# Pool-engine ordering in the mixture-of-experts setup: blanking memsets, iota, and the two selector copies to bf16

A Trainium2 kernel in raw Bass, reviewed for correctness before it was run.

## The reference

~~~python
import numpy as np
import jax
import jax.numpy as jnp
def _softmax(x, axis=-1):
    return jax.nn.softmax(x, axis=axis)
def _gelu(x):
    return jax.nn.gelu(x, approximate=True)
def _silu(x):
    return jax.nn.silu(x)
def _sigmoid(x):
    return jax.nn.sigmoid(x)
def _layernorm(x, axis=-1, eps=1e-05):
    m = jnp.mean(x, axis=axis, keepdims=True)
    v = jnp.var(x, axis=axis, keepdims=True)
    return (x - m) / jnp.sqrt(v + eps)
def _scatter_add(tgt, idx, src, axis=0):
    return tgt.at[idx].add(src)
def _segment_sum(src, seg, n):
    return jax.ops.segment_sum(src, seg, n)
kernel_name = 'mk_early_fusion_d2_tok_img256_r4_ecc6dc'
def setup_inputs(seed: int=0):
    np.random.seed(seed)
    _w = jnp.asarray
    def _rec_inputs():
        import jax
        import jax.numpy as jnp
        _rk = jax.random.key(seed)
        x = 7.22013e-05 + 1.00017 * jax.random.normal(jax.random.fold_in(_rk, 1), (8, 1, 1024, 64), jnp.float32)
        txt = 10 + 10 * jax.random.normal(jax.random.fold_in(_rk, 2), (8, 32, 64), jnp.float32)
        return (x, txt)
    x, txt = _rec_inputs()
    def _L0_tok_setup():
        import jax, jax.numpy as jnp
        import numpy as np
        T, D_IN, D_INT, D_OUT, B = (1024, 64, 64, 64, 8)
        key = jax.random.key(seed)
        ks = jax.random.split(key, 12)
        s_in = 1.0 / np.sqrt(D_IN)
        s_int = 1.0 / np.sqrt(D_INT)
        return {'x_batched': jax.random.normal(ks[0], (B, 1, T, D_IN), dtype=jnp.float32), 'd_gamma_batched': jax.random.uniform(ks[1], (T, T), dtype=jnp.float32), 'Wq': jax.random.uniform(ks[2], (D_IN, D_INT), jnp.float32, -s_in, s_in), 'bq': jax.random.uniform(ks[3], (D_INT,), jnp.float32, -s_in, s_in), 'Wk': jax.random.uniform(ks[4], (D_IN, D_INT), jnp.float32, -s_in, s_in), 'bk': jax.random.uniform(ks[5], (D_INT,), jnp.float32, -s_in, s_in), 'Wv': jax.random.uniform(ks[6], (D_IN, D_INT), jnp.float32, -s_in, s_in), 'bv': jax.random.uniform(ks[7], (D_INT,), jnp.float32, -s_in, s_in), 'Wo': jax.random.uniform(ks[8], (D_INT, D_OUT), jnp.float32, -s_int, s_int), 'bo': jax.random.uniform(ks[9], (D_OUT,), jnp.float32, -s_int, s_int), 'prelu_a': jnp.float32(0.25)}
    _L0_tok_all = _L0_tok_setup()
    _L0_tok_in = {k: v for k, v in _L0_tok_all.items() if k in ('d_gamma_batched', 'Wq', 'bq', 'Wk', 'bk', 'Wv', 'bv', 'Wo', 'bo', 'prelu_a')}
    del _L0_tok_all
    def _L0_attn_setup():
        import jax, jax.numpy as jnp
        import numpy as np
        B, N, C, H = (1024, 64, 64, 8)
        key = jax.random.key(seed)
        ks = jax.random.split(key, 6)
        return {'x': jax.random.normal(ks[0], (B, N, C), dtype=jnp.float32), 'qkv_w': jax.random.normal(ks[1], (C, 3 * C), dtype=jnp.float32) * 0.02, 'qkv_b': jax.random.normal(ks[2], (3 * C,), dtype=jnp.float32) * 0.02, 'proj_w': jax.random.normal(ks[3], (C, C), dtype=jnp.float32) * 0.02, 'proj_b': jax.random.normal(ks[4], (C,), dtype=jnp.float32) * 0.02, 'rpb_table': jax.random.normal(ks[5], (2 * N - 1, H), dtype=jnp.float32) * 0.02}
    _L0_attn_all = _L0_attn_setup()
    _L0_attn_in = {k: v for k, v in _L0_attn_all.items() if k in ('qkv_w', 'qkv_b', 'proj_w', 'proj_b', 'rpb_table')}
    del _L0_attn_all
    def _L0_ffn_setup():
        import jax, jax.numpy as jnp
        import numpy as np
        B, S, H, F, E, K = (8, 1024, 64, 128, 16, 2)
        EPS = 1e-05
        key = jax.random.key(seed)
        ks = jax.random.split(key, 9)
        sc = 0.02
        return {'x': jax.random.normal(ks[0], (B, S, H), dtype=jnp.float32), 'gate_w': jax.random.normal(ks[1], (H, E), dtype=jnp.float32) * sc, 'gate_b': jnp.zeros((E,), dtype=jnp.float32), 'w1': jax.random.normal(ks[2], (E, H, F), dtype=jnp.float32) * sc, 'b1': jnp.zeros((E, F), dtype=jnp.float32), 'w2': jax.random.normal(ks[3], (E, F, H), dtype=jnp.float32) * sc, 'b2': jnp.zeros((E, H), dtype=jnp.float32), 'gamma': jnp.ones((H,), dtype=jnp.float32), 'beta': jnp.zeros((H,), dtype=jnp.float32)}
    _L0_ffn_all = _L0_ffn_setup()
    _L0_ffn_in = {k: v for k, v in _L0_ffn_all.items() if k in ('gate_w', 'gate_b', 'w1', 'b1', 'w2', 'b2', 'gamma', 'beta')}
    del _L0_ffn_all
    def _L1_attn_setup():
        import jax, jax.numpy as jnp
        import numpy as np
        NUM_HEADS = 8
        key = jax.random.key(seed)
        ks = jax.random.split(key, 5)
        B, N, C = (8, 4096, 64)
        x = jax.random.normal(ks[0], (B, N, C), dtype=jnp.float32)
        Wq = jax.random.normal(ks[1], (C, C), dtype=jnp.float32) * 0.02
        Wkv = jax.random.normal(ks[2], (2 * C, C), dtype=jnp.float32) * 0.02
        Wproj = jax.random.normal(ks[3], (C, C), dtype=jnp.float32) * 0.02
        bproj = jnp.zeros((C,), dtype=jnp.float32)
        return {'x': x, 'Wq': Wq, 'Wkv': Wkv, 'Wproj': Wproj, 'bproj': bproj}
    _L1_attn_all = _L1_attn_setup()
    _L1_attn_in = {k: v for k, v in _L1_attn_all.items() if k in ('Wq', 'Wkv', 'Wproj', 'bproj')}
    del _L1_attn_all
    def _L1_ffn_setup():
        import jax, jax.numpy as jnp
        import numpy as np
        B, T, C = (64, 96, 64)
        NH, NKV = (4, 2)
        HD = C // NH
        NREP = NH // NKV
        NE, TOPK = (8, 2)
        HID = int(8 / 3 * C)
        EPS_RMS = 1e-06
        def _rope_tables(t_len):
            inv_freq = 1.0 / 10000.0 ** (np.arange(0, HD, 2, dtype=np.float32) / HD)
            t = np.arange(t_len, dtype=np.float32)
            freqs = np.outer(t, inv_freq)
            emb = np.concatenate([freqs, freqs], axis=-1)
            return (jnp.asarray(np.cos(emb)), jnp.asarray(np.sin(emb)))
        def _rotate_half(x):
            h = x.shape[-1] // 2
            return jnp.concatenate([-x[..., h:], x[..., :h]], axis=-1)
        def _rmsnorm(v, w):
            return v * jax.lax.rsqrt(jnp.mean(v * v, axis=-1, keepdims=True) + EPS_RMS) * w
        key = jax.random.key(seed)
        ks = jax.random.split(key, 10)
        s = lambda k, shape: jax.random.normal(k, shape, jnp.float32) * 0.02
        return {'x': jax.random.normal(ks[0], (B, T, C), jnp.float32), 'ln1_w': jnp.ones((C,), jnp.float32), 'ln2_w': jnp.ones((C,), jnp.float32), 'wq': s(ks[1], (NH * HD, C)), 'wk': s(ks[2], (NKV * HD, C)), 'wv': s(ks[3], (NKV * HD, C)), 'wo': s(ks[4], (C, C)), 'router_w': s(ks[5], (NE, C)), 'w1': s(ks[6], (NE, HID, C)), 'w2': s(ks[7], (NE, C, HID)), 'w3': s(ks[8], (NE, HID, C))}
    _L1_ffn_all = _L1_ffn_setup()
    _L1_ffn_in = {k: v for k, v in _L1_ffn_all.items() if k in ('ln1_w', 'ln2_w', 'wq', 'wk', 'wv', 'wo', 'router_w', 'w1', 'w2', 'w3')}
    del _L1_ffn_all
    return {'x': x, 'txt': txt, 'L0_tok_d_gamma_batched': _L0_tok_in['d_gamma_batched'], 'L0_tok_Wq': _L0_tok_in['Wq'], 'L0_tok_bq': _L0_tok_in['bq'], 'L0_tok_Wk': _L0_tok_in['Wk'], 'L0_tok_bk': _L0_tok_in['bk'], 'L0_tok_Wv': _L0_tok_in['Wv'], 'L0_tok_bv': _L0_tok_in['bv'], 'L0_tok_Wo': _L0_tok_in['Wo'], 'L0_tok_bo': _L0_tok_in['bo'], 'L0_tok_prelu_a': _L0_tok_in['prelu_a'], 'L0_attn_qkv_w': _L0_attn_in['qkv_w'], 'L0_attn_qkv_b': _L0_attn_in['qkv_b'], 'L0_attn_proj_w': _L0_attn_in['proj_w'], 'L0_attn_proj_b': _L0_attn_in['proj_b'], 'L0_attn_rpb_table': _L0_attn_in['rpb_table'], 'L0_ffn_gate_w': _L0_ffn_in['gate_w'], 'L0_ffn_gate_b': _L0_ffn_in['gate_b'], 'L0_ffn_w1': _L0_ffn_in['w1'], 'L0_ffn_b1': _L0_ffn_in['b1'], 'L0_ffn_w2': _L0_ffn_in['w2'], 'L0_ffn_b2': _L0_ffn_in['b2'], 'L0_ffn_gamma': _L0_ffn_in['gamma'], 'L0_ffn_beta': _L0_ffn_in['beta'], 'L1_attn_Wq': _L1_attn_in['Wq'], 'L1_attn_Wkv': _L1_attn_in['Wkv'], 'L1_attn_Wproj': _L1_attn_in['Wproj'], 'L1_attn_bproj': _L1_attn_in['bproj'], 'L1_ffn_ln1_w': _L1_ffn_in['ln1_w'], 'L1_ffn_ln2_w': _L1_ffn_in['ln2_w'], 'L1_ffn_wq': _L1_ffn_in['wq'], 'L1_ffn_wk': _L1_ffn_in['wk'], 'L1_ffn_wv': _L1_ffn_in['wv'], 'L1_ffn_wo': _L1_ffn_in['wo'], 'L1_ffn_router_w': _L1_ffn_in['router_w'], 'L1_ffn_w1': _L1_ffn_in['w1'], 'L1_ffn_w2': _L1_ffn_in['w2'], 'L1_ffn_w3': _L1_ffn_in['w3']}
def reference(x, txt, L0_tok_d_gamma_batched, L0_tok_Wq, L0_tok_bq, L0_tok_Wk, L0_tok_bk, L0_tok_Wv, L0_tok_bv, L0_tok_Wo, L0_tok_bo, L0_tok_prelu_a, L0_attn_qkv_w, L0_attn_qkv_b, L0_attn_proj_w, L0_attn_proj_b, L0_attn_rpb_table, L0_ffn_gate_w, L0_ffn_gate_b, L0_ffn_w1, L0_ffn_b1, L0_ffn_w2, L0_ffn_b2, L0_ffn_gamma, L0_ffn_beta, L1_attn_Wq, L1_attn_Wkv, L1_attn_Wproj, L1_attn_bproj, L1_ffn_ln1_w, L1_ffn_ln2_w, L1_ffn_wq, L1_ffn_wk, L1_ffn_wv, L1_ffn_wo, L1_ffn_router_w, L1_ffn_w1, L1_ffn_w2, L1_ffn_w3):
    import jax
    import jax.numpy as jnp
    def _L0_tok_ref(x_batched, d_gamma_batched, Wq, bq, Wk, bk, Wv, bv, Wo, bo, prelu_a):
        import jax, jax.numpy as jnp
        import numpy as np
        T, D_IN, D_INT, D_OUT, B = (1024, 64, 64, 64, 8)
        x = x_batched.reshape(x_batched.shape[0], T, D_IN)
        q = x @ Wq + bq
        k = x @ Wk + bk
        v = x @ Wv + bv
        scores = jnp.einsum('btd,bsd->bts', q, k)
        retained = jnp.einsum('bts,bsd->btd', d_gamma_batched * scores, v)
        y = retained @ Wo + bo
        out = jnp.where(y >= 0, y, prelu_a * y)
        return out
    def _L0_attn_ref(x, qkv_w, qkv_b, proj_w, proj_b, rpb_table):
        import jax, jax.numpy as jnp
        import numpy as np
        B, N, C, H = (1024, 64, 64, 8)
        Bw, Nw, Cd = x.shape
        nh = rpb_table.shape[1]
        dh = Cd // nh
        scale = dh ** (-0.5)
        qkv = (x @ qkv_w + qkv_b).reshape(Bw, Nw, 3, nh, dh)
        q, k, v = (qkv[:, :, 0], qkv[:, :, 1], qkv[:, :, 2])
        attn = jnp.einsum('bnhd,bmhd->bhnm', q * scale, k)
        coords = jnp.arange(Nw)
        rel_idx = coords[:, None] - coords[None, :] + (Nw - 1)
        bias = jnp.transpose(rpb_table[rel_idx], (2, 0, 1))
        attn = jax.nn.softmax(attn + bias[None], axis=-1)
        out = jnp.einsum('bhnm,bmhd->bnhd', attn, v).reshape(Bw, Nw, Cd)
        return out @ proj_w + proj_b
    def _L0_ffn_ref(x, gate_w, gate_b, w1, b1, w2, b2, gamma, beta):
        import jax, jax.numpy as jnp
        import numpy as np
        B, S, H, F, E, K = (8, 1024, 64, 128, 16, 2)
        EPS = 1e-05
        gate_logits = x @ gate_w + gate_b
        topk_vals, topk_idx = jax.lax.top_k(gate_logits, K)
        topk_w = jax.nn.softmax(topk_vals, axis=-1)
        h = jax.nn.relu(jnp.einsum('bsh,ehf->bsef', x, w1) + b1)
        expert_out = jnp.einsum('bsef,efh->bseh', h, w2) + b2
        sel = jnp.take_along_axis(expert_out, topk_idx[:, :, :, None], axis=2)
        moe = jnp.sum(topk_w[..., None] * sel, axis=2)
        y = x + moe
        mu = jnp.mean(y, axis=-1, keepdims=True)
        var = jnp.var(y, axis=-1, keepdims=True)
        return (y - mu) / jnp.sqrt(var + EPS) * gamma + beta
    def _L1_attn_ref(x, Wq, Wkv, Wproj, bproj):
        import jax, jax.numpy as jnp
        import numpy as np
        NUM_HEADS = 8
        B, N, C = x.shape
        h = NUM_HEADS
        d = C // h
        q = jnp.einsum('bnc,oc->bno', x, Wq).reshape(B, N, h, d).transpose(0, 2, 1, 3)
        kv = jnp.einsum('bnc,oc->bno', x, Wkv).reshape(B, N, 2, h, d)
        k = kv[:, :, 0].transpose(0, 2, 1, 3)
        v = kv[:, :, 1].transpose(0, 2, 1, 3)
        q = jax.nn.elu(q) + 1.0
        k = jax.nn.elu(k) + 1.0
        k_sum = k.sum(axis=2)
        D_inv = 1.0 / jnp.maximum(jnp.einsum('bhnd,bhd->bhn', q, k_sum), 1e-06)
        context = jnp.einsum('bhnd,bhne->bhde', k, v)
        attn = jnp.einsum('bhnd,bhde->bhne', q, context) * D_inv[..., None]
        out = attn.transpose(0, 2, 1, 3).reshape(B, N, C)
        out = jnp.einsum('bnc,oc->bno', out, Wproj) + bproj
        return out
    def _L1_ffn_ref(x, ln1_w, ln2_w, wq, wk, wv, wo, router_w, w1, w2, w3):
        import jax, jax.numpy as jnp
        import numpy as np
        B, T, C = (64, 96, 64)
        NH, NKV = (4, 2)
        HD = C // NH
        NREP = NH // NKV
        NE, TOPK = (8, 2)
        HID = int(8 / 3 * C)
        EPS_RMS = 1e-06
        def _rope_tables(t_len):
            inv_freq = 1.0 / 10000.0 ** (np.arange(0, HD, 2, dtype=np.float32) / HD)
            t = np.arange(t_len, dtype=np.float32)
            freqs = np.outer(t, inv_freq)
            emb = np.concatenate([freqs, freqs], axis=-1)
            return (jnp.asarray(np.cos(emb)), jnp.asarray(np.sin(emb)))
        def _rotate_half(x):
            h = x.shape[-1] // 2
            return jnp.concatenate([-x[..., h:], x[..., :h]], axis=-1)
        def _rmsnorm(v, w):
            return v * jax.lax.rsqrt(jnp.mean(v * v, axis=-1, keepdims=True) + EPS_RMS) * w
        Bx, Tx, Cx = x.shape
        h = _rmsnorm(x, ln1_w)
        q = (h @ wq.T).reshape(Bx, Tx, NH, HD).transpose(0, 2, 1, 3)
        k = (h @ wk.T).reshape(Bx, Tx, NKV, HD).transpose(0, 2, 1, 3)
        v = (h @ wv.T).reshape(Bx, Tx, NKV, HD).transpose(0, 2, 1, 3)
        cos, sin = _rope_tables(Tx)
        cos, sin = (cos[None, None], sin[None, None])
        q = q * cos + _rotate_half(q) * sin
        k = k * cos + _rotate_half(k) * sin
        k = jnp.repeat(k, NREP, axis=1)
        v = jnp.repeat(v, NREP, axis=1)
        scores = jnp.einsum('bhtd,bhsd->bhts', q, k) / jnp.sqrt(jnp.float32(HD))
        causal = jnp.tril(jnp.ones((Tx, Tx), dtype=bool))
        scores = jnp.where(causal[None, None], scores, jnp.float32(-1e+30))
        att = jax.nn.softmax(scores, axis=-1)
        y = jnp.einsum('bhts,bhsd->bhtd', att, v).transpose(0, 2, 1, 3).reshape(Bx, Tx, Cx)
        x = x + y @ wo.T
        flat = _rmsnorm(x, ln2_w).reshape(-1, Cx)
        probs = jax.nn.softmax(flat @ router_w.T, axis=-1)
        tp, ti = jax.lax.top_k(probs, TOPK)
        tp = tp / (jnp.sum(tp, axis=-1, keepdims=True) + 1e-09)
        weights = jnp.sum(tp[..., None] * jax.nn.one_hot(ti, NE, dtype=flat.dtype), axis=1)
        out = jnp.zeros_like(flat)
        for e in range(NE):
            hh = jax.nn.silu(flat @ w1[e].T) * (flat @ w3[e].T)
            out = out + weights[:, e:e + 1] * (hh @ w2[e].T)
        return x + out.reshape(Bx, Tx, Cx)
    h = _L0_tok_ref(x, L0_tok_d_gamma_batched, L0_tok_Wq, L0_tok_bq, L0_tok_Wk, L0_tok_bk, L0_tok_Wv, L0_tok_bv, L0_tok_Wo, L0_tok_bo, L0_tok_prelu_a)
    h = jnp.concatenate([h, txt], axis=1)
    h = h + _L0_attn_ref(_layernorm(h, axis=-1), L0_attn_qkv_w, L0_attn_qkv_b, L0_attn_proj_w, L0_attn_proj_b, L0_attn_rpb_table)
    h = h + _L0_ffn_ref(_layernorm(h, axis=-1), L0_ffn_gate_w, L0_ffn_gate_b, L0_ffn_w1, L0_ffn_b1, L0_ffn_w2, L0_ffn_b2, L0_ffn_gamma, L0_ffn_beta)
    h = h + _L1_attn_ref(_layernorm(h, axis=-1), L1_attn_Wq, L1_attn_Wkv, L1_attn_Wproj, L1_attn_bproj)
    h = h + _L1_ffn_ref(_layernorm(h, axis=-1), L1_ffn_ln1_w, L1_ffn_ln2_w, L1_ffn_wq, L1_ffn_wk, L1_ffn_wv, L1_ffn_wo, L1_ffn_router_w, L1_ffn_w1, L1_ffn_w2, L1_ffn_w3)
    return h
_drawn_inputs = setup_inputs
def setup_inputs(seed=0):
    import zlib
    import numpy as np
    out = dict(_drawn_inputs(seed))
    spreads = {'L0_ffn_gate_b': (0.0, 2.0),
     'L0_ffn_b1': (0.0, 2.0),
     'L0_ffn_b2': (0.0, 2.0),
     'L0_ffn_gamma': (1.0, 0.6),
     'L0_ffn_beta': (0.0, 2.0),
     'L1_attn_bproj': (0.0, 2.0),
     'L1_ffn_ln1_w': (1.0, 0.6),
     'L1_ffn_ln2_w': (1.0, 0.6)}
    factors = {'L0_tok_bo': 35.101,
     'L0_attn_qkv_w': 23.052,
     'L0_attn_qkv_b': 53.407,
     'L0_attn_proj_w': 22.632,
     'L0_attn_proj_b': 64.0,
     'L0_attn_rpb_table': 64.0,
     'L0_ffn_gate_w': 8.0,
     'L0_ffn_w1': 8.0,
     'L0_ffn_w2': 8.0,
     'L1_attn_Wq': 64.0,
     'L1_attn_Wkv': 56.743,
     'L1_attn_Wproj': 57.811,
     'L1_ffn_wq': 8.0,
     'L1_ffn_wk': 8.0,
     'L1_ffn_wv': 8.0,
     'L1_ffn_wo': 8.0,
     'L1_ffn_router_w': 8.0,
     'L1_ffn_w1': 8.0,
     'L1_ffn_w2': 8.0,
     'L1_ffn_w3': 8.0}
    for name, (base, spread) in spreads.items():
        noise = np.random.default_rng([zlib.crc32(name.encode()), seed]).standard_normal(out[name].shape)
        drawn = base * np.exp(spread * noise) if base else spread * noise
        out[name] = jnp.asarray(drawn.astype(out[name].dtype))
    for name, factor in factors.items():
        out[name] = (out[name] * factor).astype(out[name].dtype)
    return out
~~~

## The kernel before

This version failed with a data race:

~~~text
RaceCondition: Serialization hazard (Pool instruction with Q7 core 4 writing SBUF partitions 64-79 then Pool instruction with Q7 core 0 writing SBUF partitions 64-79): the earlier instruction is Pool instruction #233 and engine Pool is only synchronized with Pool instructions through #232 when the current instruction issues; two Q7 cores both reading, or both writing, the same 16 SBUF partitions at the same time can corrupt data and hang the Pool engine (seen on trn2 hardware). Make the Pool engine wait for the earlier instruction's completion before it issues the current one.
Earlier instruction:
I-12028 :  PL Iota out=[dt.float32@mo0_iota_set:[[16, 128], [1, 16]]] pattern=[[1, 16]] base=0 channel_multiplier=0  update:S[mo0_iota_set]++1
Current instruction:
I-12031 :  PL TensorCopy out=[dt.bfloat16@mo0_sel_set+131072:[[2048, 48], [1, 2048]]] in=[dt.float32@mo0_sone_set+131072:[[2048, 48], [1, 2048]]]  update:S[mo0_sel_made]++1
~~~

Parts that the change does not touch are left out, as marked.

~~~python
from contextlib import ExitStack
import numpy as np
import concourse.bass as bass
from concourse import mybir
F32 = mybir.dt.float32
BF16 = mybir.dt.bfloat16
U32 = mybir.dt.uint32
ALU = mybir.AluOpType
ACT = mybir.ActivationFunctionType
AX = mybir.AxisListType
P = 128
B = 8
TX = 1024
TT = 32
N = TX + TT
C = 64
NT = 9
FULL = 8
NPAD = NT * P
BANK = 512
TH = N // 3
LN_EPS = 1e-5
RMS_EPS = 1e-6
class Names:
    def __init__(self, nc, ctx, stage):
        self.nc, self.ctx, self.stage = nc, ctx, stage
    def sb(self, name, shape, dt=F32):
        return self.ctx.enter_context(self.nc.sbuf_tensor(f"{self.stage}_{name}", shape, dt))
    def sems(self, *names):
        made = [self.ctx.enter_context(self.nc.semaphore(f"{self.stage}_{n}")) for n in names]
        self.ctx.callback(self.clear, made)
        return made
    def pool_dma(self, const, n):
        return [const["ctx"].enter_context(self.nc.semaphore(f"{self.stage}_pool_dma{i}")) for i in range(n)]
# ... lines 35 to 75 left out
def token_mix(nc, a, const, ps, h_out):
    nt = FULL
    NS = 2 * nt
    V0 = 4 * C
    place = {"activate": 1, "y_turn": 2, "x_turn": 3, "qk": 5, "v": 9, "rest": 7, "stack": 10}
    ACC, SIDE = (2, 3), (5, 6, 7)
    QK_BANK, V_BANK = (7, 5, 6, 7), 5
    with ExitStack() as ctx:
# ... lines 84 to 121 left out
        S = dict(zip(names, nm.sems(*names)))
# ... lines 123 to 132 left out
        NW = 16 * 12
# ... lines 134 to 385 left out
def heads_prep(nc, a, const, ps, h_in, qt_d, kt_d, v_d, vt_d):
    H, D = 8, 8
    R = 64
    with ExitStack() as ctx:
# ... lines 390 to 418 left out
        NB = 5
# ... lines 420 to 651 left out
MASKED = -1e30
# ... lines 653 to 670 left out
def attend(nc, a, const, ps, stage, causal, qt_d, kt_d, v_d, vt_d, o_d, corner=None):
    U = 4
    PPB = kt_d.shape[1]
    pairs = B * PPB
    RM = 96 if causal else 0
    MR = 8
    D = 16 if causal else 8
    DV = D + 1
    groups, maxes = third_groups(causal), max_chunks(causal)
    NG, NC, NM = len(groups), sum(len(g) for _, g in groups), len(maxes)
    RING, MRING = 8, 3
# ... lines 682 to 686 left out
    with ExitStack() as ctx:
        nm = Names(nc, ctx, stage)
        QW = 2 if causal else 1
# ... lines 690 to 714 left out
        IT = pairs // U
        NL = 16 * (4 if causal else 5)
        QT = 3
        AHEAD = 3 * round(NM * 0.28 / 3)
        BETWEEN = AHEAD // 3
# ... lines 720 to 1004 left out
def project(nc, a, const, ps, stage, heads, D, o_d, w_in_d, bias_d, res_d, h_out, least=None):
    NO = o_d.shape[1]
    DV = D + 1
    HR = heads * DV
    with ExitStack() as ctx:
# ... lines 1010 to 1031 left out
        S = dict(zip(names, nm.sems(*names)))
# ... lines 1033 to 1036 left out
        SPAN = [(0, 7), (7, 8), (8, 9)]
        res_b = res_d.rearrange("(b n) c -> b n c", n=N)
        out_b = h_out.rearrange("(b n) c -> b n c", n=N)
        NW = 16 * (3 if bias_d is not None else 2)
# ... lines 1041 to 1201 left out
                    dve.tensor_tensor(att[0:n, t0:t1, :].rearrange("p t (h d) -> p (t h) d", d=D), got[:, :, 0:D],
                                      rden[0:n, t0:t1, :].rearrange("p t h -> p (t h)").unsqueeze(2)
                                      .broadcast_to([n, (t1 - t0) * heads, D]), ALU.mult).then_inc(S["att_made"], 1)
            def back(b, par):
                dve.wait_ge(S["y_mm"], b + 1)
                if bias_d is not None:
                    dve.wait_ge(S["resb_made"], b + 1)
                    more = resb[:, :, :]
                else:
                    arrived(dve, res_in, b, par)
                    arrived(dve, tail_in, b, par)
                    more = res[:, par, :, :]
                at_least(dve, S["stored"], b * 32)
                dve.tensor_tensor(hn[:, 0:FULL, :], ps[:, 5, :].rearrange("p (t c) -> p t c", c=C), more[:, 0:FULL, :],
                                  ALU.add).then_inc(S["hn_made"], 1)
                dve.tensor_tensor(hn[0:TT, FULL, :], ps[0:TT, 6, 0:C], more[0:TT, FULL, :], ALU.add).then_inc(S["hn_made"], 1)
            def step(b, par, first, last):
                if not last:
                    add_parts(b + 1, 1 - par)
                    front(b + 1, 1 - par)
                if not first:
                    back(b - 1, 1 - par)
            dve.wait_ge(S["wa_made"], 1)
            dve.tensor_tensor(wr[:, :], wf[:, :], wA[:, :], ALU.subtract).then_inc(S["wr_made"], 1)
            dve.wait_ge(S["wb_made"], 1)
            dve.tensor_tensor(wC[C:P, :], wr[C:P, :], wB[C:P, :], ALU.subtract).then_inc(S["wc_made"], 1)
            dve.wait_ge(S["tail_set"], 3)
            add_parts(0, 0)
            front(0, 0)
            by_two(dve, step)
            back(B - 1, (B - 1) % 2)
MT = 6
MN = MT * P
MK = B * N // MN
EN = MN // 2
def moe(nc, a, const, ps, stage, relu, E, h_in, outer, h_out, gate_w, gate_b, norm_w, w1_d, b1_d, w3_d, w2_d, b2_d,
        sel_d):
    hidden = w1_d.shape[1]
    NH = -(-hidden // P)
    NW = 1 if relu else 2
    WC = NW * hidden
    E3 = 3 * E
    U = 2
    RING = 2
    assert (U * NH) % RING == 0 and (MK - 3) % U == 0
    if relu:
        place = {"sums": 1, "y_turn": 2, "add": 3, "moments": 4, "end_root": 5, "end": 6, "scale": 7,
                 "stats": 1, "aggregate": 2, "root": 3, "norm": 4, "t0": 5, "t0_cp": 6, "logits": 7, "top": 8, "gap": 9,
                 "exp": 10, "pick": 10, "share": 11, "parts": 12, "w_turn": 13, "w_turn_cp": 13}
    else:
        place = {"sums": 1, "y_turn": 2, "add": 3, "end": 5,
                 "stats": 0, "root": 1, "norm": 2, "t0": 3, "t0_cp": 3, "logits": 4, "top": 4, "gap": 5, "exp": 6, "pick": 6,
                 "share": 7, "parts": 7, "w_turn": 8, "w_turn_cp": 8}
    assert max(place.values()) < NH - 2
    with ExitStack() as ctx:
        nm = Names(nc, ctx, stage)
        wf = nm.sb("wf", [P, WC])
        gw = nm.sb("gw", [P, 2, E])
        w2 = nm.sb("w2", [P, NH, C])
        sel = nm.sb("sel", [P, NH * P], BF16)
        sone = nm.sb("sone", [P, NH * P])
        iota = nm.sb("iota", [P, E])
        nw = nm.sb("nw", [P, C])
        gb = nm.sb("gb", [P, 2, C])
        gbias = nm.sb("gbias", [P, E])
        b1 = nm.sb("b1", [P, NH])
        b2 = nm.sb("b2", [P, 2, 2, C])
        b2s = nm.sb("b2s", [P, 3, 2, C], BF16)
        h = nm.sb("h", [P, 2, MT, C])
        bst = nm.sb("bst", [P, MT, 6])
        stats = nm.sb("stats", [P, MT, 2])
        var = nm.sb("var", [P, MT])
        sq = nm.sb("sq", [P, MT])
        rstd = nm.sb("rstd", [P, MT])
        cen = nm.sb("cen", [P, MT, C])
        xn = nm.sb("xn", [P, 2, MT, C])
        x1 = nm.sb("x1", [P, 2, EN])
        lg = nm.sb("lg", [P, MT, E])
        m8 = nm.sb("m8", [P, MT, 8])
        i8 = nm.sb("i8", [P, MT, 8], U32)
        idx = nm.sb("idx", [P, MT, 2])
        gap = nm.sb("gap", [P, MT, E])
        ex = nm.sb("ex", [P, MT, E])
        eq = nm.sb("eq", [P, 2, MT, E])
        mask = nm.sb("mask", [P, MT, E])
        top = nm.sb("top", [P, MT, E])
        prob = nm.sb("prob", [P, MT, E])
        tot = nm.sb("tot", [P, 5, MT])
        wt = nm.sb("wt", [P, MT, E])
        wrest = nm.sb("wrest", [P, MT, E])
        stk = nm.sb("stk", [P, MT, C], BF16)
        wT = nm.sb("wT", [P, 2, EN], BF16)
        act1 = nm.sb("act1", [P, RING, 2, EN])
        wbs = nm.sb("wbs", [P, RING, 2, EN])
        sw = nm.sb("sw", [P, RING, 2, EN])
        g = nm.sb("g", [P, RING, 2, EN])
        y = nm.sb("y", [P, EN])
        hb = nm.sb("hb", [P, MT, C])
        xb = nm.sb("xb", [P, MT, C])
        y1 = nm.sb("y1", [P, MT, C])
        bst2 = nm.sb("bst2", [P, MT, 6])
        stats2 = nm.sb("stats2", [P, MT, 2])
        var2 = nm.sb("var2", [P, MT])
        sq2 = nm.sb("sq2", [P, MT])
        rstd2 = nm.sb("rstd2", [P, MT])
        cen2 = nm.sb("cen2", [P, MT, C])
        ln = nm.sb("ln", [P, 3, MT, C])
        res = nm.sb("res", [P, MT, C])
        names = ("blank", "w_in", "gate_in", "vec_in", "rows_in", "e_in", "iota_set", "sel_made",
                 "b2_hi", "b2_rest", "st_made", "agg_made", "var_made", "root_made", "rstd_made", "cen_made", "xn_made",
                 "t_mm", "t_cp", "lg_mm", "lg_made", "max_made", "gap_made",
                 "exp_made", "share_made", "stk_made", "wt_mm", "wt_cp", "z_mm", "z3_mm", "wb_mm", "act_made", "wb_cp",
                 "sw_made", "g_made", "acc_mm", "y_cp", "yt_mm", "add_made", "end_made", "var2_made", "root2_made",
                 "ln_made", "gamma_made", "beta_made", "res_made", "stored")
        S = dict(zip(names, nm.sems(*names)))
        h_sem = nm.sems("h_in0", "h_in1")
        block = ctx.enter_context(nc.Block())
        WB, SIDE, ACC = 4, 6, 7
        def hr(i):
            return min(P, hidden - i * P)
        def steps(eng, step):
            step(0, 0, True, False)
            with eng.Fori(0, (MK - 3) // U) as it:
                for u in range(U):
                    step(it * U + (1 + u), (1 + u) % 2, False, False)
            step(MK - 2, MK % 2, False, False)
            step(MK - 1, (MK - 1) % 2, False, True)
        def beside(k, par, first, last, n, end_parts, route_parts):
            for name, part in end_parts:
                if place[name] == n and not first:
                    part(k - 1, 1 - par)
            for name, part in route_parts:
                if place[name] == n and not last:
                    part(k + 1, 1 - par)
        def rows_of(d, k, s):
            return d[bass.ds(k * MN + s * EN, EN), :].rearrange("(t p) c -> p t c", p=P)
        def tiles_of(t, s):
            return t.rearrange("p (t s) c -> p s t c", s=2)[:, s, :, :]
        NVEC = 16 * (3 if relu else 1)
        NROWS = 16 * (1 + (1 if hidden % P else 0) + (7 if relu else 0))
        NEND = 16 * (2 if relu else 4)
        @block.sync
        def _(sp):
            for r in (0, C):
                sp.dma_start(wf[r:r + C, 0:hidden], w1_d).then_inc(S["w_in"], 16)
                if not relu:
                    sp.dma_start(wf[r:r + C, hidden:2 * hidden], w3_d).then_inc(S["w_in"], 16)
            for k in range(2):
                for s in range(2):
                    sp.dma_start(tiles_of(h[:, k, :, :], s), rows_of(h_in, k, s)).then_inc(h_sem[k], 16)
            if relu:
                sp.dma_start(gbias[:, :], gate_b.rearrange("(o c) -> o c", o=1).broadcast_to([P, E])).then_inc(S["vec_in"], 16)
                for i, n in enumerate(("L0_ffn_gamma", "L0_ffn_beta")):
                    sp.dma_start(gb[:, i, :], a[n].rearrange("(o c) -> o c", o=1).broadcast_to([P, C])).then_inc(S["vec_in"], 16)
            else:
                sp.dma_start(nw[:, :], norm_w.rearrange("(o c) -> o c", o=1).broadcast_to([P, C])).then_inc(S["vec_in"], 16)
            sp.wait_ge(S["blank"], 3 if relu else 2)
            for s in range(2):
                sp.dma_start(gw[s * C:(s + 1) * C, s, :], gate_w).then_inc(S["gate_in"], 16)
                sp.dma_start(sone[s * C:s * C + E3, :], sel_d).then_inc(S["gate_in"], 16)
            whole = hidden // P
            sp.dma_start(w2[:, 0:whole, :], w2_d[0:whole * P, :].rearrange("(i p) c -> p i c", p=P)).then_inc(S["rows_in"], 16)
            if hidden % P:
                sp.dma_start(w2[0:hidden % P, whole, :], w2_d[whole * P:hidden, :]).then_inc(S["rows_in"], 16)
            if relu:
                sp.dma_start(b1[:, :], b1_d).then_inc(S["rows_in"], 16)
                for s in range(2):
                    for i in range(3):
                        sp.dma_start(b2[s * C + i * E:s * C + (i + 1) * E, 0, s, :], b2_d).then_inc(S["rows_in"], 16)
            def end_rows(k):
                at_least(sp, S["res_made"], k)
                for s in range(2):
                    sp.dma_start(tiles_of(hb[:, :, :], s), rows_of(h_in if relu else outer, k, s)).then_inc(S["e_in"], 16)
                    if not relu:
                        sp.dma_start(tiles_of(xb[:, :, :], s), rows_of(h_in, k, s)).then_inc(S["e_in"], 16)
            def store(k):
                sp.wait_ge(S["res_made"], k + 1)
                for s in range(2):
                    sp.dma_start(rows_of(h_out, k, s), tiles_of(res[:, :, :], s)).then_inc(S["stored"], 16)
            def step(k, par, first, last):
                if not last and not (isinstance(k, int) and k == MK - 2):
                    sp.wait_ge(S["xn_made"], k + 1)
                    apart(sp, const)
                    for s in range(2):
                        sp.dma_start(tiles_of(h[:, par, :, :], s), rows_of(h_in, k + 2, s)).then_inc(h_sem[par], 16)
                end_rows(k)
                if not first:
                    store(k - 1)
            steps(sp, lambda k, par, first, last: step(k, par, first, last))
            store(MK - 1)
            sp.wait_ge(S["stored"], 32 * MK)
        @block.gpsimd
        def _(pool):
            pool.memset(gw[:, :, :], 0.0).then_inc(S["blank"], 1)
            if relu:
                pool.memset(b2[:, 0, :, :], 0.0).then_inc(S["blank"], 1)
            pool.memset(stk[:, :, :], 0.0).then_inc(S["blank"], 1)
            pool.iota(iota[:, :], pattern=[[1, E]], base=0, channel_multiplier=0,
                      allow_small_or_imprecise_dtypes=True).then_inc(S["iota_set"], 1)
            pool.wait_ge(S["gate_in"], 16 * 4)
            for s in range(2):
                pool.tensor_copy(sel[s * C:s * C + E3, :], sone[s * C:s * C + E3, :]).then_inc(S["sel_made"], 1)
            def scale(j, par):
                pool.wait_ge(S["ln_made"], j + 1)
                pool.tensor_tensor(ln[:, 1, :, :], ln[:, 0, :, :], gb[:, 0, :].unsqueeze(1).broadcast_to([P, MT, C]),
                                   ALU.mult).then_inc(S["gamma_made"], 1)
                pool.wait_ge(S["gamma_made"], j + 1)
                pool.tensor_tensor(ln[:, 2, :, :], ln[:, 1, :, :], gb[:, 1, :].unsqueeze(1).broadcast_to([P, MT, C]),
                                   ALU.add).then_inc(S["beta_made"], 1)
                pool.wait_ge(S["beta_made"], j + 1)
                pool.wait_ge(S["e_in"], (j + 1) * NEND)
                at_least(pool, S["stored"], j * 32)
                pool.tensor_tensor(res[:, :, :], ln[:, 2, :, :], hb[:, :, :], ALU.add).then_inc(S["res_made"], 1)
            end_parts = (("scale", scale),) if relu else ()
            def step(k, par, first, last):
                for n in range(NH):
                    m, r = hr(n), (par * NH + n) % RING
                    if not relu:
                        pool.wait_ge(S["act_made"], k * NH + n + 1)
                        pool.wait_ge(S["wb_cp"], k * NH + n + 1)
                        at_least(pool, S["g_made"], k * NH + n - RING + 1)
                        pool.tensor_tensor(sw[0:m, r, :, :], act1[0:m, r, :, :], wbs[0:m, r, :, :], ALU.mult)\
                            .then_inc(S["sw_made"], 1)
                    beside(k, par, first, last, n, end_parts, ())
            steps(pool, step)
            for _, part in end_parts:
                part(MK - 1, (MK - 1) % 2)
        @block.tensor
        def _(pe):
            def t0(j, par):
                pe.wait_ge(S["xn_made"], j + 1)
                at_least(pe, S["add_made"], j - 1)
                apart(pe, const)
                for t in range(MT // 2):
                    mm = pe.transpose(ps[:, SIDE, t * P:(t + 1) * P],
                                      xn[:, par, 2 * t:2 * t + 2, :].rearrange("p s c -> p (s c)"), const["eye"][:, :])
                mm.then_inc(S["t_mm"], 1)
            def logits(j, par):
                pe.wait_ge(S["t_cp"], j + 1)
                apart(pe, const)
                for t in range(MT // 2):
                    mm = pe.matmul(ps[:, SIDE, t * 2 * E:(t + 1) * 2 * E], x1[:, par, t * P:(t + 1) * P],
                                   gw[:, :, :].rearrange("p s e -> p (s e)"), start=True, stop=True)
                mm.then_inc(S["lg_mm"], 1)
            def w_turn(j, par):
                pe.wait_ge(S["stk_made"], j * 3 + 3)
                pe.wait_ge(S["lg_made"], j + 1)
                apart(pe, const)
                for t in range(MT // 2):
                    mm = pe.transpose(ps[:, SIDE, :].bitcast(BF16)[:, t * P:(t + 1) * P],
                                      stk[:, 2 * t:2 * t + 2, :].rearrange("p s e -> p (s e)"), const["eye16"][:, :])
                mm.then_inc(S["wt_mm"], 1)
            def y_turn(j, par):
                pe.wait_ge(S["y_cp"], j + 1)
                pe.wait_ge(S["wt_cp"], (j + 2) if not (isinstance(j, int) and j == MK - 1) else MK)
                apart(pe, const)
                for t in range(MT // 2):
                    mm = pe.transpose(ps[:, SIDE, t * P:(t + 1) * P], y[:, t * P:(t + 1) * P], const["eye"][:, :])
                mm.then_inc(S["yt_mm"], 1)
            def z(par, n, w0, bank):
                m = hr(n)
                for s in range(2):
                    mm = pe.matmul(ps[0:m, bank + s, 0:EN], wf[s * C:(s + 1) * C, w0 + n * P:w0 + n * P + m],
                                   x1[s * C:(s + 1) * C, par, :], start=True, stop=True)
                return mm
            def over(k, par, n, last):
                if n < NH:
                    return k, par, n
                return None if last else (k + 1, 1 - par, n - NH)
            def up1(at):
                k, par, n = at
                if n == 0:
                    pe.wait_ge(S["t_cp"], k + 1)
                at_least(pe, S["act_made"], k * NH + n - (1 if relu else 0))
                apart(pe, const)
                z(par, n, 0, 2 * ((par * NH + n) % 2) if relu else 0).then_inc(S["z_mm"], 1)
            def up3(at):
                k, par, n = at
                at_least(pe, S["g_made"], k * NH + n)
                apart(pe, const)
                z(par, n, hidden, 2).then_inc(S["z3_mm"], 1)
            def spread(at):
                k, par, n = at
                at_least(pe, S["g_made" if relu else "wb_cp"], k * NH + n)
                if n == 0:
                    pe.wait_ge(S["wt_cp"], k + 1)
                apart(pe, const)
                m = hr(n)
                for s in range(2):
                    mm = pe.matmul(ps[0:m, WB + s, 0:EN], sel[s * C:s * C + E3, n * P:n * P + m],
                                   wT[s * C:s * C + E3, par, :], start=True, stop=True)
                mm.then_inc(S["wb_mm"], 1)
            def down(k, par, n):
                pe.wait_ge(S["g_made"], k * NH + n + 1)
                m = hr(n)
                if n == 0:
                    at_least(pe, S["y_cp"], k)
                apart(pe, const)
                if n == 0 and relu:
                    for x in range(3):
                        for s in range(2):
                            pe.matmul(ps[s * C:(s + 1) * C, ACC, 0:EN], b2s[:, x, s, :], wT[:, par, :],
                                      start=x == 0, stop=False)
                for s in range(2):
                    mm = pe.matmul(ps[s * C:(s + 1) * C, ACC, 0:EN], w2[0:m, n, :],
                                   g[0:m, (par * NH + n) % RING, s, :], start=n == 0 and not relu, stop=n == NH - 1)
                mm.then_inc(S["acc_mm"], 1)
            end_parts = (("y_turn", y_turn),)
            route_parts = (("t0", t0), ("logits", logits), ("w_turn", w_turn))
            def step(k, par, first, last):
                for n in range(NH):
                    two, one = over(k, par, n + 2, last), over(k, par, n + 1, last)
                    if two:
                        up1(two)
                    if relu:
                        if one:
                            spread(one)
                    else:
                        if two:
                            spread(two)
                        if one:
                            up3(one)
                    down(k, par, n)
                    beside(k, par, first, last, n, end_parts, route_parts)
            pe.wait_ge(S["gate_in"], 16 * 4)
            for _, part in route_parts:
                part(0, 0)
            pe.wait_ge(S["w_in"], 16 * 2 * NW)
            pe.wait_ge(S["sel_made"], 2)
            if relu:
                pe.wait_ge(S["b2_hi"], 3)
            pe.wait_ge(S["rows_in"], NROWS)
            up1((0, 0, 0))
            if relu:
                up1((0, 0, 1))
                spread((0, 0, 0))
            else:
                spread((0, 0, 0))
                up1((0, 0, 1))
                spread((0, 0, 1))
                up3((0, 0, 0))
            steps(pe, step)
            y_turn(MK - 1, (MK - 1) % 2)
        @block.scalar
        def _(act):
            def root(j, par):
                act.wait_ge(S["var_made"], j + 1)
                act.activation(sq[:, :], var[:, :], ACT.Sqrt).then_inc(S["root_made"], 1)
            def turned(j, par):
                act.wait_ge(S["t_mm"], j + 1)
                act.activation(x1[:, par, :], ps[:, SIDE, 0:EN], ACT.Identity).then_inc(S["t_cp"], 1)
            def exp(j, par):
                act.wait_ge(S["gap_made"], j + 1)
                act.activation(ex[:, :, :], gap[:, :, :], ACT.Exp).then_inc(S["exp_made"], 1)
            def w_turned(j, par):
                act.wait_ge(S["wt_mm"], j + 1)
                act.activation(wT[:, par, :], ps[:, SIDE, :].bitcast(BF16)[:, 0:EN], ACT.Identity).then_inc(S["wt_cp"], 1)
            def sums(j, par):
                act.wait_ge(S["acc_mm"], (j + 1) * NH)
                at_least(act, S["yt_mm"], j)
                act.activation(y[:, :], ps[:, ACC, 0:EN], ACT.Identity).then_inc(S["y_cp"], 1)
            def end_root(j, par):
                act.wait_ge(S["var2_made"], j + 1)
                act.activation(sq2[:, :], var2[:, :], ACT.Sqrt).then_inc(S["root2_made"], 1)
            end_parts = (("sums", sums),) + ((("end_root", end_root),) if relu else ())
            route_parts = (("root", root), ("t0_cp", turned), ("exp", exp), ("w_turn_cp", w_turned))
            def step(k, par, first, last):
                for n in range(NH):
                    m, r = hr(n), (par * NH + n) % RING
                    act.wait_ge(S["z_mm"], k * NH + n + 1)
                    at_least(act, S["g_made" if relu else "sw_made"], k * NH + n - RING + 1)
                    if relu:
                        zb = 2 * r
                        act.activation(act1[0:m, r, :, :], ps[0:m, zb:zb + 2, 0:EN], ACT.Relu, bias=b1[0:m, n:n + 1])\
                            .then_inc(S["act_made"], 1)
                    else:
                        act.activation(act1[0:m, r, :, :], ps[0:m, 0:2, 0:EN], ACT.Silu).then_inc(S["act_made"], 1)
                        act.wait_ge(S["wb_mm"], k * NH + n + 1)
                        act.activation(wbs[0:m, r, :, :], ps[0:m, WB:WB + 2, 0:EN], ACT.Identity).then_inc(S["wb_cp"], 1)
                    beside(k, par, first, last, n, end_parts, route_parts)
            for _, part in route_parts:
                part(0, 0)
            act.wait_ge(S["rows_in"], NROWS)
            steps(act, step)
            for _, part in end_parts:
                part(MK - 1, (MK - 1) % 2)
        @block.vector
        def _(dve):
            def made(j, name):
                dve.wait_ge(S[name], j + 1)
            def norm_stats(j, par):
                arrived(dve, h_sem, j, par, 2)
                if relu:
                    for t in range(MT):
                        st = dve.bn_stats(bst[:, t, :], h[:, par, t, :])
                    st.then_inc(S["st_made"], 1)
                else:
                    dve.tensor_tensor(cen[:, :, :], h[:, par, :, :], h[:, par, :, :], ALU.mult).then_inc(S["st_made"], 1)
                    made(j, "st_made")
                    dve.tensor_reduce(stats[:, :, 0], cen[:, :, :], AX.X, ALU.add).then_inc(S["agg_made"], 1)
                    made(j, "agg_made")
                    dve.tensor_scalar(var[:, :], stats[:, :, 0], 1.0 / C, RMS_EPS, ALU.mult, ALU.add)\
                        .then_inc(S["var_made"], 1)
# ... lines 1605 to 1647 left out
            SHARES = 9 if relu else 13
# ... lines 1649 to 1747 left out
            norm_stats(0, 0)
            dve.wait_ge(S["iota_set"], 1)
            dve.wait_ge(S["blank"], 3 if relu else 2)
            for name, part in route_parts[1:]:
                part(0, 0)
# ... lines 1753 to 1765 left out
def linear_attn(nc, a, const, ps, h_in, o_d):
    H, D = 8, 8
    DV = D + 1
    with ExitStack() as ctx:
# ... lines 1770 to 1793 left out
        S = dict(zip(names, nm.sems(*names)))
# ... lines 1795 to 1798 left out
        TILES = [(0, 4), (4, 8), (8, 9)]
# ... lines 1800 to 1957 left out
def causal_prep(nc, a, const, ps, h_in, u_d, qt_d, kt_d, v_d, vt_d):
    HQ, HK, D = 4, 2, 16
    HR = HQ + HK
    with ExitStack() as ctx:
# ... lines 1962 to 1993 left out
        S = dict(zip(names, nm.sems(*names)))
# ... lines 1995 to 1999 left out
        TILES = [(0, 4), (4, 8), (8, 9)]
# ... lines 2001 to 2281 left out
def program(nc, a, out, stages=(0, 1, 2, 3, 4, 5), taps=False):
    with ExitStack() as ctx:
        ps = ctx.enter_context(nc.psum_tensor("ps", [P, 8, BANK], F32))
        const = {
            "eye": ctx.enter_context(nc.sbuf_tensor("eye", [P, P], F32)),
            "eye16": ctx.enter_context(nc.sbuf_tensor("eye16", [P, P], BF16)),
            "ctx": ctx,
            "passed": ctx.enter_context(nc.semaphore("passed")),
        }
        def dram(name, shape, dt=F32):
            return nc.dram_tensor(name, shape, dt, kind="ExternalOutput" if taps else "Internal").ap()
# ... lines 2293 to 2327 left out
def kernel(**inputs):
# ... lines 2329 to 2334 left out
    for name, value in layout({k: _np.asarray(v) for k, v in inputs.items()}).items():
        arrays[f"in_{name}"] = value
        args[name] = nc.dram_tensor(f"in_{name}", value.shape, _mybir.dt.from_np(value.dtype), kind="ExternalInput").ap()
    out = nc.dram_tensor("out_0_dram", (B * N, C), _mybir.dt.float32, kind="ExternalOutput").ap()
# ... lines 2339 to 2342 left out
~~~

## The change

The change makes the Pool engine wait for its own earlier setup instructions before it converts the expert selector from fp32 to bf16. The selector occupies two partition blocks, one starting at 0 and one at 64, and the Q7 cores that serve the second block differ from those that served the full-height memsets and the iota. Waits on `blank`, `iota_set` and, after each copy, `sel_made` keep different cores from touching the same 16 partitions at the same time. The rest of the stage is unchanged.

~~~diff
--- before.py
+++ after.py
@@ -1398,10 +1398,13 @@
             pool.memset(stk[:, :, :], 0.0).then_inc(S["blank"], 1)
             pool.iota(iota[:, :], pattern=[[1, E]], base=0, channel_multiplier=0,
                       allow_small_or_imprecise_dtypes=True).then_inc(S["iota_set"], 1)
             pool.wait_ge(S["gate_in"], 16 * 4)
+            pool.wait_ge(S["blank"], 3 if relu else 2)
+            pool.wait_ge(S["iota_set"], 1)
             for s in range(2):
                 pool.tensor_copy(sel[s * C:s * C + E3, :], sone[s * C:s * C + E3, :]).then_inc(S["sel_made"], 1)
+                pool.wait_ge(S["sel_made"], s + 1)
             def scale(j, par):
                 pool.wait_ge(S["ln_made"], j + 1)
                 pool.tensor_tensor(ln[:, 1, :, :], ln[:, 0, :, :], gb[:, 0, :].unsqueeze(1).broadcast_to([P, MT, C]),
                                    ALU.mult).then_inc(S["gamma_made"], 1)
~~~

## The check

The check is the build for the chip, then a run in the instruction-level simulator with its race detector on. The run must end, and the outputs must be finite and agree with the reference within bounds. The ways it can end:

A. it passes
B. a data race: two accesses to the same memory (SBUF, PSUM or DRAM) that nothing orders, a PSUM bank conflict among them
C. a semaphore race: a wait that different increments can meet, or an increment or clear that is not ordered with a wait and can change what the wait sees
D. deadlock or hang: instructions wait on each other for ever, whether the build finds the cycle, the simulator stops, or the run times out
E. NaN or inf turns up in an output or on the way
F. wrong values: finite, but they differ from the reference by more than the check allows
G. a read of memory that was never written or still holds another tile's data, or an access out of bounds
H. the build refuses the kernel: no space, an operand or instruction that the hardware rules do not allow, or a check of the builder such as low-precision accumulation
I. the chip stops the program with an error

## The review, before the run

**The reported hazard.** The iota covers partitions 0–127, so core 4 writes 64–79. The `s = 1` copy starts at partition 64, and the report shows core 0 serving its first 16 partitions. Pool was synchronized only through #232, one instruction short of the iota. That fits the old chain: `sp.wait_ge(S["blank"], 3 if relu else 2)` precedes the DMAs that raise `gate_in`, which covers the memsets but not the iota. The new `pool.wait_ge(S["iota_set"], 1)` closes that gap directly. The `blank` wait repeats an order already present.

**Counts.**
- `blank`: with `relu`, the memsets of `gw`, `b2` and `stk` give 3. Without it, `gw` and `stk` give 2. Both match the new wait.
- `iota_set`: one increment, wait for 1.
- `gate_in`: two `gw` and two `sone` DMAs give 64, and `16 * 4` is 64.
- `sel_made`: the copy with `s = 0` gives 1 and is waited for before `s = 1` issues. The second gives 2 and is waited for before any later Pool work. PE still waits for 2.

Every increment that Pool newly waits for comes from a Pool instruction issued earlier, so no cycle can form. The setup runs once per stage, outside `eng.Fori`. The existing `gamma_made` waits already use this same-engine pattern.

**Between and after the copies.** In `mo0`, E3 = 48, so the copies cover 0–47 and 64–111. In the second MoE, E3 = 24, so they cover 0–23 and 64–87. The wait inside the loop separates the two copies. The final wait protects the following full-height `scale` operations or the `sw[0:m, ...]` products. Those later operations start at partition 0, so each core keeps its own slice from one to the next. The data dependence from `ln` plane 0 through planes 1 and 2 to `res` is ordered by `gamma_made` and `beta_made`.

**Selector and uninitialised reads.** `sone` is not blanked, but only the rows loaded by DMA are copied. PE reads only `sel[s * C:s * C + E3, ...]`. The other columns of `stk` are zeroed before DVE writes `stk`, because DVE waits on `blank`. `b2` is zeroed before its DMAs.

**Trips and rings.** MK = 8448 / 768 = 11. The loop covers k = 1..8, followed by 9 and 10, with matching parities. NH is 16 in `mo0`. The report's `[1, 2048]` confirms that width. With RING = 2, the `act1` reuse wait `g_made >= k*NH+n-1` means tile n−2 is finished. The z banks alternate 0–1 and 2–3 in both PE and ScalarE code. WB uses banks 4–5, SIDE 6 and ACC 7.

**SIDE bank.** `y_turn(k-1)` waits for `wt_cp` k+1, already produced in the previous step. `t0(k+1)` waits for `add_made` k. `logits` follows `t_cp`, and `w_turn` follows `lg_made`. The final `y_turn` uses MK, which equals the total count.

**Numerics.** The change adds only waits. The selector appears to be a 0/1 pattern, which bf16 holds exactly. The weights and `b2` are carried as three bf16 parts. The visible bf16 transposes write aligned, contiguous runs of 128.

**Build.** No tensor, semaphore or operand is added. The earlier version reached execution of `mo0`, so its build went through.

**Least trust.** The earlier run stopped in `mo0` setup. It gives no evidence about the MoE body, `linear_attn`, `causal_prep`, the causal `attend` or the second MoE. A Pool instruction at a nonzero start partition in an omitted part could show the same hazard. The visible MoE code contains no further instance.

Chances: A 66%, B 17%, C 3%, D 3%, E 1%, F 6%, G 2%, H 1%, I 1%.

Forecast: A

## The result

The version deadlocked.

~~~text
DeadlockException: Deadlock detected!
simulate(): machine quiescent with 6 timeline(s) still parked — deadlock:
  core 0 I-24080: parked on SemWait { wait: SyncWait { sync_type: semaphore, id: 121, ant_name: Some("mo1_act_made"), wait_mode: sem_ge_imm, wait_value: Some(5), wait_reg: None }, receive_overhead_ns: 8 }
  core 0 I-24437: parked on SemWait { wait: SyncWait { sync_type: semaphore, id: 121, ant_name: Some("mo1_act_made"), wait_mode: sem_ge_imm, wait_value: Some(5), wait_reg: None }, receive_overhead_ns: 12 }
  core 0 I-25466: parked on SemWait { wait: SyncWait { sync_type: semaphore, id: 107, ant_name: Some("mo1_t_mm"), wait_mode: sem_ge_imm, wait_value: Some(2), wait_reg: None }, receive_overhead_ns: 8 }
  core 0 I-25468: parked on DeviceAcquire { device: Engine { engine: Activation, component: WAIT_STAGE }, role: OTHER, parts: DeviceParts { mask: 65535, mode: 0 } }
  core 0 I-25929: parked on SemWait { wait: SyncWait { sync_type: semaphore, id: 196, ant_name: Some("mo1_sw_made"), wait_mode: sem_ge_imm, wait_value: Some(5), wait_reg: None }, receive_overhead_ns: 11 }
  core 0 I-27006: parked on SemWait { wait: SyncWait { sync_type: semaphore, id: 149, ant_name: Some("mo1_res_made"), wait_mode: sem_ge_reg, wait_value: None, wait_reg: Some("SP_tmp_23958") }, receive_overhead_ns: 0 }
  Core 0: PE waits for ACT, ACT waits for PE.
  The program has branches, so an instruction said to be still to come may never run.
  Core 0: PE is stuck at I-24437 (EventSemaphore, just before kernel.py:1467): mo1_act_made (Sem121) is 4 and must be >= 5. ACT I-25469 (Activation, kernel.py:1581) would add 1, but comes 2 instructions after I-25466, where ACT is stuck; 50 more instructions would add to it.
  Core 0: ACT is stuck at I-25466 (Activation, kernel.py:1555): mo1_t_mm (Sem107) is 1 and must be >= 2. PE I-24456 (Matmult, kernel.py:1439) would add 1, but comes 15 instructions after I-24437, where PE is stuck; 3 more instructions would add to it.
  Core 0: PL is stuck at I-24080 (EventSemaphore, just before kernel.py:1426): mo1_act_made (Sem121) is 4 and must be >= 5. ACT I-25469 (Activation, kernel.py:1581) would add 1, but comes 2 instructions after I-25466, where ACT is stuck; 50 more instructions would add to it.
  Core 0: DVE is stuck at I-25929 (EventSemaphore, just before kernel.py:1747): mo1_sw_made (Sem196) is 4 and must be >= 5. PL I-24081 (TensorTensor, kernel.py:1426) would add 1, but comes 1 instruction after I-24080, where PL is stuck; 50 more instructions would add to it.
[cut]
~~~

## The repair

A later version passed the same check. Against the failing version:

~~~diff
--- before.py
+++ after.py
@@ -1239,26 +1239,25 @@
     hidden = w1_d.shape[1]
     NH = -(-hidden // P)
     NW = 1 if relu else 2
     WC = NW * hidden
     E3 = 3 * E
     U = 2
     RING = 2
     assert (U * NH) % RING == 0 and (MK - 3) % U == 0
     if relu:
-        place = {"sums": 1, "y_turn": 2, "add": 3, "moments": 4, "end_root": 5, "end": 6, "scale": 7,
-                 "stats": 1, "aggregate": 2, "root": 3, "norm": 4, "t0": 5, "t0_cp": 6, "logits": 7, "top": 8, "gap": 9,
-                 "exp": 10, "pick": 10, "share": 11, "parts": 12, "w_turn": 13, "w_turn_cp": 13}
+        place = {"sums": 1, "y_turn": 2, "add": 3, "moments": 4, "end_root": 6, "end": 6, "scale": 7,
+                 "stats": 0, "aggregate": 1, "root": 3, "norm": 4, "t0": 5, "t0_cp": 6, "logits": 7, "top": 8, "gap": 9,
+                 "exp": 11, "pick": 10, "share": 11, "parts": 12, "w_turn": 13, "w_turn_cp": 14}
     else:
-        place = {"sums": 1, "y_turn": 2, "add": 3, "end": 5,
-                 "stats": 0, "root": 1, "norm": 2, "t0": 3, "t0_cp": 3, "logits": 4, "top": 4, "gap": 5, "exp": 6, "pick": 6,
-                 "share": 7, "parts": 7, "w_turn": 8, "w_turn_cp": 8}
-    assert max(place.values()) < NH - 2
+        place = {"sums": 1, "y_turn": 1, "add": 2, "end": 4,
+                 "stats": 0, "root": 1, "norm": 1, "t0": 3, "t0_cp": 4, "logits": 4, "top": 5, "gap": 5, "exp": 6, "pick": 6,
+                 "share": 7, "parts": 7, "w_turn": 8, "w_turn_cp": 9}
     with ExitStack() as ctx:
         nm = Names(nc, ctx, stage)
         wf = nm.sb("wf", [P, WC])
         gw = nm.sb("gw", [P, 2, E])
         w2 = nm.sb("w2", [P, NH, C])
         sel = nm.sb("sel", [P, NH * P], BF16)
         sone = nm.sb("sone", [P, NH * P])
         iota = nm.sb("iota", [P, E])
         nw = nm.sb("nw", [P, C])
~~~

## Why

**The stage.** Every semaphore in the report begins with `mo1_`, the second MoE, where `relu` is false. There `hidden` is 8 × 170 = 1360, so NH = 11. The report agrees: five written-out steps of 11 tiles give 55 increments of `act_made`. Four are done, one is named, and 50 remain.

**PE in code order.** In `step`, tile `n` first runs `up1(two)` with `two` at `n + 2`, then `spread(two)`, `up3(one)` and `down`, and only then `beside(...)`. `up1` holds `at_least(pe, S["act_made"], k * NH + n - (1 if relu else 0))`. Without `relu` nothing is subtracted. So before PE reaches its parts at place p it needs `act_made` ≥ k·NH + p + 2, which means ScalarE has finished tile p + 1.

**ScalarE in code order.** Its `step` does tile n, raises `act_made`, copies `wbs`, and then runs `beside` for n. A wait in a part at place p therefore stands before tile p + 1.

**The collision.** The table has `"t0": 3, "t0_cp": 3`. In the first step (k = 0), ScalarE finishes tiles 0 to 3, so `act_made` is 4. It then enters `turned(1, ...)` and waits for `t_mm` ≥ 2. The value is 1, from the prologue's `t0(0, 0)`.

PE at n = 3 enters `up1` for tile 5 and waits for `act_made` ≥ 5. The `t0` that would raise `t_mm` to 2 stands after that wait. The increment of `act_made` to 5 stands after ScalarE's wait. Neither can move.

Pool waits for the same `act_made` ≥ 5, and DVE waits for `sw_made` ≥ 5 from Pool. SP waits on `res_made`, of which no increment has come. None of these is part of the PE–ScalarE cycle.

**The change under review.** It did not create the cycle. Its waits lie in the setup, and Pool is already past them, at its fifth product. The previous version stopped with a race in `mo0`, before `mo1` began.

**What cures it.** `"t0_cp": 4` lets ScalarE finish tile 4 before it waits. `act_made` reaches 5, PE passes `up1`, and PE issues `t0` at n = 3. This removes the cycle rather than hiding it.

`"w_turn": 8, "w_turn_cp": 8` had the same shape. PE at n = 8 needs `act_made` ≥ k·NH + 10, and ScalarE would wait for `wt_mm` before tile 9. The run stopped earlier, so this second cycle follows from counting only. `"w_turn_cp": 9` removes it.

`assert max(place.values()) < NH - 2` had to go, because 9 < 9 is false. Place 9 is still early enough. At n = 9 PE needs all 11 increments of the step, so ScalarE is past its place 9 when PE waits for `wt_cp` in `spread` of the next step's tile 0.

**What is not needed for this message.** In the `relu` table, `up1` subtracts one, so PE at place p needs only tile p done. All engines had left `mo0` with `"w_turn": 13, "w_turn_cp": 13`, so the edits to that table do not bear on this deadlock.

In the other table, the moves of `y_turn`, `add`, `end`, `norm` and `top` do not touch the two waits of the cycle. Whether any of them prevents a further stall on DVE, whose step is left out, is not settled. A minimal version with only `t0_cp` at 4, `w_turn_cp` at 9 and the assert dropped was not run.

## On a chip

It would hang on a chip too. Both waits precede the increments they need in two in-order instruction streams, and the Trainium skill's page "Debugging Trainium Hangs" lists an unsatisfiable set of semaphore waits as a cause of kernel hangs. This rests on the code and that page; no chip run is shown.

## The review in hindsight

What went wrong is an omission beside "`t0(k+1)` waits for `add_made` k. `logits` follows `t_cp`, and `w_turn` follows `lg_made`." Those wait values are right. The review did not check where each wait sits among the tiles of its engine, and so did not ask whether ScalarE's `t0_cp` could stand at the same place as PE's `t0`.

The printed code showed that it could not: `"t0": 3, "t0_cp": 3`, `up1(two)` ahead of `beside` in PE's step, and a wait on `act_made` with no subtraction when `relu` is false.

The trips paragraph worked only with NH = 16. Its statement "The z banks alternate 0–1 and 2–3 in both PE and ScalarE code" holds only for the `relu` branch. In the other branch `up1` always uses banks 0 and 1, which is why PE must wait for the latest activation. The second MoE was never walked with NH = 11.

"so no cycle can form" was right for the added Pool waits, and the race they addressed was indeed closed. The least-trust paragraph rightly named the second MoE as unproven, yet deadlock received only 3%.

## What to carry to other kernels

When a fix moves a run past its first failure, trace the later stages as if they were new, with their own branch flags and tile counts. In a software pipeline with side tasks at numbered places, write out for each engine whether the look-ahead wait or the side task comes first. If a producer must pass a wait on its consumer's tile p + 1 before its task at place p, and the consumer runs each place's tasks after that place's tile, the consumer's matching task must stand at p + 1 or later. Check this for every branch, since one subtraction in a wait can leave the same placement free of this cycle in one and fatal in the other.
